# A change to a kernel

A Trainium2 kernel in raw Bass. Each change is traced through the code before it is run; then its result is given, and at the end why.

## The inputs

The reference program's inputs, by name, type and shape:

~~~text
x: float32 [8, 512, 256]
ctx_1024: float32 [8, 1024, 256]
L0_xattn_cos: float32 [1024, 32]
L0_xattn_sin: float32 [1024, 32]
L0_xattn_ln_lat_g: float32 [256]
L0_xattn_ln_lat_b: float32 [256]
L0_xattn_ln_ctx_g: float32 [256]
L0_xattn_ln_ctx_b: float32 [256]
L0_xattn_Wq: float32 [256, 1024]
L0_xattn_Wkv: float32 [256, 2048]
L0_xattn_Wo: float32 [1024, 256]
L0_xattn_bo: float32 [256]
L0_ffn_shared_up: float32 [1, 256, 1024]
L0_ffn_shared_down: float32 [1, 1024, 256]
L0_ffn_routed_up: float32 [8, 256, 1024]
L0_ffn_routed_down: float32 [8, 1024, 256]
L0_ffn_router_w: float32 [256, 8]
~~~

## The kernel

This version passes the check below. Parts that the changes do not touch are left out, as marked.

~~~python
from contextlib import ExitStack
from dataclasses import dataclass
import math
import concourse.bass as bass
from concourse import mybir
F32 = mybir.dt.float32
F32R = mybir.dt.float32r
I32 = mybir.dt.int32
ALU = mybir.AluOpType
ACT = mybir.ActivationFunctionType
AX = mybir.AxisListType
P = 128
# ... lines 13 to 16 left out
class Shapes:
    def __init__(self, x, ctx, cos, Wq, routed_up):
# ... lines 19 to 23 left out
        self.KD = self.D // P
        self.QT = self.N // P
        self.KT = self.S // P
        self.E = routed_up.shape[0]
        self.F = routed_up.shape[2]
# ... lines 29 to 39 left out
def prepare(nc, sh, es, mem, x, ctx_in, cos, sin, lat_g, lat_b, ctx_g, ctx_b, Wq, Wkv, Wo, wpack, keep):
    KD, KT, QT, PAIRS, D, N = sh.KD, sh.KT, sh.QT, sh.PAIRS, sh.D, sh.N
# ... lines 42 to 44 left out
    def sb(name, shape, at=None, dt=F32):
        if at is not None and at > free[0]:
            mem.enter_context(nc.sbuf_tensor(f"ahead_of_{name}", [P, at - free[0]], F32))
# ... lines 48 to 50 left out
        return mem.enter_context(nc.sbuf_tensor(name, shape, dt))
    def sem(name):
        return es.enter_context(nc.semaphore(name))
# ... lines 54 to 57 left out
    AT = dict(k_two=0, k_rope=2048, x_raw=4096, probs=7168, k_two_split=13312, o=15360, o6=18432, x_all=25088, v1=30224,
              whole=32272, xn_T=33296, den_sb=34320)
    trig4 = sb("trig4", [P, 2, KT, 4, HD2], AT["k_two"])
    trig = sb("trig", [P, 2, KT, HD2], AT["k_rope"])
    xfull = sb("xfull0", [P, KD, N], AT["x_raw"])
    w_raw = sb("w_raw", [P, KD, 2, sh.INNER], AT["probs"])
    ctx = sb("ctx0", [P, KT, D], AT["k_two_split"])
    full_all = sb("full0", [P, 2, KD, HS], AT["o"])
    full = [full_all[:, h] for h in range(2)]
    xt = sb("x0", [P, QT, D], AT["o6"])
    w_five = sb("w_five", [P, PAIRS - 3, 2, 2, KD, P], AT["x_all"], F32R)
    wv_raw = sb("wv_raw", [P, KD, sh.INNER], AT["v1"])
    w_two = sb("w_two", [P, 2, 2, KD, P], AT["whole"], F32R)
    xn = sb("xn0", [P, QT, D], AT["xn_T"])
    neg_half = sb("neg_half", [P, KT], AT["den_sb"])
# ... lines 73 to 75 left out
    assert free[0] <= AT["den_sb"] + N // 2
    k1_two = full_all[:].rearrange("p h k n -> p (h k n)").rearrange("p (s n) -> p s n", s=2)
    tp = [mem.enter_context(nc.psum_tensor(f"tp{i}", [P, 4, P], F32)) for i in range(8)]
# ... lines 79 to 92 left out
    raw = w_raw[:].rearrange("p k t (c n) -> p c t k n", n=P)
# ... lines 94 to 98 left out
    def rest_parts():
        for k in range(KD):
            yield raw[:, 2, :, k], w_two[:, :, 0, k], w_two[:, :, 1, k]
        for k in range(KD):
            for t in range(2):
                yield raw[:, 3:, t, k], w_five[:, :, t, 0, k], w_five[:, :, t, 1, k]
# ... lines 105 to 117 left out
        to = wpack.rearrange("c p n -> p c n")
        sp.wait_ge(s_lo, KD)
        sp.dma_start(to[:, 0:2], w_all[:].rearrange("p c t a k n -> p c (t a k n)").bitcast(F32)).then_inc(s_wout, 16)
    def copy_weights(sp, i, free, signal):
# ... lines 122 to 124 left out
        sp.dma_start(w_all[:, i].bitcast(F32), (w_two[:], w_five[:, 0])[i].bitcast(F32)).then_inc(signal, 16)
    def store_weights(sp):
        to = wpack.rearrange("c p n -> p c n")
# ... lines 128 to 147 left out
    def vector(v):
# ... lines 149 to 156 left out
        def apply(dst, src):
            for t in range(QT):
                last = v.tensor_scalar(dst[:, t], src[:, t], xmv[:, t, 0:1], xr[:, t:t + 1], ALU.subtract, ALU.mult)
# ... lines 160 to 174 left out
        for t in BY_DVE:
            v.tensor_scalar(ctx[:, t], ctx[:, t], mv[:, t, 0:1], r[:, t:t + 1], ALU.subtract, ALU.mult).then_inc(s_cnormv, 1)
        for k in range(KD):
            v.wait_ge(s_hi, k + 1)
            v.tensor_tensor(w_all[:, :, :, 1, k], raw[:, 0:2, :, k], w_all[:, :, :, 0, k].bitcast(F32), ALU.subtract).then_inc(s_lo, 1)
        v.wait_ge(s_gb, 64)
        for k in range(KD):
            v.wait_ge(s_cfull, k + 1)
            v.tensor_scalar(full[0][:, k], tp[k][:].rearrange("p a b -> p (a b)"), gb[:, 0, k:k + 1], gb[:, 1, k:k + 1],
                            ALU.mult, ALU.add).then_inc(s_cwhole, 1)
        for h in range(2):
# ... lines 186 to 189 left out
            v.tensor_tensor(ctxs[h][:, 1], full[h], ctxs[h][:, 0].bitcast(F32), ALU.subtract).then_inc(s_clo, 1)
# ... lines 191 to 196 left out
    def vector_wv(v):
        for k in range(KD):
            v.wait_ge(s_wvhi, k + 1)
            v.tensor_tensor(wv_part(1, k), wv_whole(k), wv_part(0, k).bitcast(F32), ALU.subtract).then_inc(s_wvlo, 1)
    def vector_rest(v, n, m):
        for i, (whole, high, low) in enumerate(rest_parts()):
            if n <= i < m:
                v.wait_ge(s_hirest, i + 1)
                v.tensor_tensor(low, whole, high.bitcast(F32), ALU.subtract).then_inc(s_lorest, 1)
    def vector_x(v):
        v.wait_ge(s_xrstd, 2)
        for t in range(QT):
            last = v.tensor_scalar(xt[:, t], xn[:, t], xmv[:, t, 0:1], xr[:, t:t + 1], ALU.subtract, ALU.mult)
        last.then_inc(s_xnorm, 1)
    def vector_lats(v):
        v.wait_ge(s_xfull, KD)
        v.tensor_tensor(lats[:, 1], xfull[:], lats[:, 0].bitcast(F32), ALU.subtract).then_inc(s_lats, 1)
    def tensor(pe):
        pe.wait_ge(s_const, 1)
        for n in range(2):
            pe.wait_ge(s_trig4, n + 1)
            for k in range(KT):
                last = pe.transpose(tp[4 + 2 * n + k // 4][:, k % 4], trig4[:, n, k].rearrange("p r d -> p (r d)"), ident[:])
            last.then_inc(s_tabT, 1)
        for half in range(2):
            pe.wait_ge(s_cnorm, 2 + half)
            pe.wait_ge(s_cnormv, 2 + 3 * half)
            for k in range(KD):
                for j in range(4):
                    last = pe.transpose(tp[2 * half + k][:, j], ctx[:, 4 * half + j, k * P:(k + 1) * P], ident[:])
# ... lines 227 to 229 left out
    def tensor_x(pe):
        pe.wait_ge(s_xnorm, 2)
        for k in range(KD):
            for j in range(4):
                last = pe.transpose(tp[4 + k][:, j], xt[:, j, k * P:(k + 1) * P], ident[:])
# ... lines 235 to 238 left out
    def scalar(act):
        for n, ap in enumerate((cos, sin)):
            act.dma_start(trig[:, n], ap.rearrange("(p t) d -> p t d", p=P)).then_inc(s_trig, 16)
        def table(n, dst):
            act.wait_ge(s_tabT, n + 1)
            for k in range(2):
                last = act.activation(dst[:, 512 * k:512 * k + 512], tp[4 + 2 * n + k][:].rearrange("p a b -> p (a b)"), ACT.Copy)
            last.then_inc(s_tab, 1)
        def wv_high(k):
            act.wait_ge(s_wvin, 16)
            act.activation(wv_part(0, k), wv_whole(k), ACT.Copy).then_inc(s_wvhi, 1)
        act.wait_ge(s_trig, 32)
        act.activation(trig4[:, 0], trig[:, 0].unsqueeze(2).broadcast_to((P, KT, 4, HD2)), ACT.Copy).then_inc(s_trig4, 1)
        for q, sign in ((0, -1.0), (1, 1.0)):
            last = act.activation(trig4[:, 1, :, q::2], trig[:, 1].unsqueeze(2).broadcast_to((P, KT, 2, HD2)), ACT.Copy, scale=sign)
        last.then_inc(s_trig4, 1)
        act.wait_ge(s_win, 32)
        for k in range(KD):
            act.activation(w_all[:, :, :, 0, k], raw[:, 0:2, :, k], ACT.Copy).then_inc(s_hi, 1)
# ... lines 258 to 263 left out
        for half in range(2):
            for k in range(KD):
                act.wait_ge(s_ctr, 2 * half + k + 1)
                last = scale_shift(act, ctxs[half][:, 0, k], tp[2 * half + k], 0, k)
                if half == 1:
                    last = scale_shift(act, full[half][:, k], tp[2 * half + k], 0, k)
# ... lines 270 to 272 left out
    def scalar_rest(act, n, m):
        for i, (whole, high, low) in enumerate(rest_parts()):
            if n <= i < m:
                act.wait_ge(s_wrest, 32)
                act.activation(high, whole, ACT.Copy).then_inc(s_hirest, 1)
    def scalar_x(act, k):
        act.wait_ge(s_xtr, k + 1)
        scale_shift(act, xfull[:, k], tp[4 + k], 2, k)
        scale_shift(act, lats[:, 0, k], tp[4 + k], 2, k).then_inc(s_xfull, 1)
# ... lines 282 to 285 left out
def attention(nc, sh, es, mem, prep, x, ctx_in, bo, router_w, wpack, ctxT, latT, start, xn_d, xnT, xs, den_d, rden_d, keep, e_less):
    KD, KT, QT, PAIRS, D, B, N, S, HD, E = sh.KD, sh.KT, sh.QT, sh.PAIRS, sh.D, sh.B, sh.N, sh.S, sh.HD, sh.E
    def sb(name, shape, dt=F32):
        return mem.enter_context(nc.sbuf_tensor(name, shape, dt))
    def ps(name, shape, dt=F32):
        return es.enter_context(nc.psum_tensor(name, shape, dt))
    def sem(name):
        return es.enter_context(nc.semaphore(name))
# ... lines 294 to 357 left out
    sums = sb("sums", [P, 6, N])
    p_sum, u_sb = [sums[:, 2 * i:2 * i + 2] for i in range(2)], [sums[:, 4 + i] for i in range(2)]
# ... lines 360 to 371 left out
    sizes = dict(wv=math.prod(wv.shape[1:]), ctx_all=math.prod(ctx_all.shape[1:]), lats=math.prod(lats.shape[1:]),
                 w_all=math.prod(w_all.shape[1:]), tabs=2 * S, wo=PAIRS * D, k_two=2 * S, k_rope=S, ctx_raw=QT * D, x_raw=QT * D,
                 v0=KT * 2 * P, probs=PROBS * 2 * N, k_split=4 * S, o=PAIRS * N, q_all=5 * N, sums=6 * N, x_all=2 * QT * D + QT * DW,
# ... lines 375 to 456 left out
    def sync(sp, shared_weights, first_rows):
# ... lines 458 to 465 left out
        def exchange(two=k_two, signal=s_swap):
            for q in range(4):
                sp.dma_start(two[32 * q:32 * q + 32, 1], two[32 * (q ^ 1):32 * (q ^ 1) + 32, 0]).then_inc(signal, 16)
# ... lines 469 to 472 left out
        for i in range(2):
            sp.sem_inc(s_stage[i], 16)
        sp.sem_inc(s_dena, 16)
        sp.sem_inc(s_denc, 16)
        sp.sem_inc(s_rden, 32)
# ... lines 478 to 483 left out
        def store_stage(b, kind, n, at):
# ... lines 485 to 487 left out
            elif kind == "x":
# ... lines 489 to 570 left out
    def gpsimd(pool):
        prep["gpsimd"](pool)
        def number(dst, pattern, base, per_partition):
            return pool.iota(dst, pattern=pattern, base=base, channel_multiplier=per_partition, allow_small_or_imprecise_dtypes=True)
# ... lines 575 to 605 left out
        def low_stage(kind, n, at, copied):
            pool.wait_ge(s_projout, copied)
            src = xn_T[:, n] if kind == "t" else whole[at % 2]
            pool.tensor_tensor(stage[at % 2][:, 1], src, stage[at % 2][:, 0].bitcast(F32), ALU.subtract).then_inc(s_lo, 1)
        step = [0]
        def then(b, ins):
# ... lines 612 to 614 left out
            pool.sem_inc(s_rpass, 1)
        def label_rows(b):
# ... lines 617 to 619 left out
            pool.sem_inc(s_rpass, 1)
            then(b, pool.tensor_scalar(xn_rows[:, :, D + 1], r_best[0], float(E), None, ALU.add))
        def scatter_rows(b):
            pool.wait_ge(s_rtot, b + 1)
            then(b, pool.tensor_tensor(xn_rows[:, :, D + 2], r_less[:, :, E], r_rtot, ALU.mult))
            pool.tensor_tensor(xn_rows[:, :, D + 3], r_rtot, xn_rows[:, :, D + 2], ALU.subtract).then_inc(s_rmeta, 1)
            assert step[0] == META_STEPS, step[0]
            pool.wait_ge(s_rmeta, b + 1)
            pool.sem_inc(s_rpass, 1)
            pool.wait_ge(s_ridx, b + 1)
            pool.sem_inc(s_rpass, 1)
# ... lines 631 to 634 left out
        def slot(b, p):
# ... lines 636 to 641 left out
            elif p < NORMS:
# ... lines 643 to 653 left out
    def tensor(pe):
        pe.sem_inc(s_pv, PROBS - 2)
        pe.sem_inc(s_phase, FIRST)
# ... lines 657 to 731 left out
        for at, (kind, i, n) in enumerate(FIRST_USES):
# ... lines 733 to 737 left out
            elif kind == "q":
# ... lines 739 to 754 left out
        def transpose_halves(src, k, normed, at):
            pe.wait_ge(s_normed, normed)
            pe.sem_inc(s_phase, 1)
# ... lines 758 to 789 left out
        def slot(b, p):
# ... lines 791 to 804 left out
            def rows():
                for i, (at, kind, n) in enumerate(plan(b, p)):
                    if kind not in "cxt":
                        continue
# ... lines 809 to 813 left out
                    elif kind == "x":
# ... lines 815 to 917 left out
        return dict(sums=last_sums, out=last_out, rows=last_rows, route=last_route)
    def scalar(act, split_weights):
        act.sem_inc(s_exp, 2)
        act.sem_inc(s_u, 1)
        act.sem_inc(s_dencp, 1)
        act.sem_inc(s_lgout, 1)
        def exponentiate(j):
            act.activation(probs[:, j % PROBS], scores[j % 2][:], ACT.Exp, scale=float(HD) ** -0.5).then_inc(s_exp, 1)
        def copy_k(half, src, to=kT):
            act.activation(to[:, 512 * half:512 * half + 512], proj[src][:], ACT.Copy).then_inc(s_projout, 1)
        both = proj_all[:].rearrange("p h n -> p (h n)")
        def copy_q(i, src):
            act.activation(q_split[i][:, 0], proj[src][:], ACT.Copy).then_inc(s_qhi, 1)
            act.activation(qT[:], proj[src][:], ACT.Copy).then_inc(s_projout, 1)
        def copy_queries(i):
            src = proj_all[:, :, 0:N // 2]
            act.activation(q_split[i][:, 0].rearrange("p (h n) -> p h n", h=2), src, ACT.Copy).then_inc(s_qhi, 1)
            act.activation(qT[:].rearrange("p (h n) -> p h n", h=2), src, ACT.Copy).then_inc(s_projout, 1)
        def copy_v(i, vbank, src):
            act.activation(v_nat[i][:, 2 * vbank:2 * vbank + 2].rearrange("p t n -> p (t n)"),
                           proj[src][:], ACT.Copy).then_inc(s_projout, 1)
        def copy_keys():
            act.activation(kT, both, ACT.Copy).then_inc(s_projout, 1)
        def copy_values_of(i, part):
            act.activation(v_nat[i][:, 4 * part:4 * part + 4].rearrange("p t n -> p (t n)"), both, ACT.Copy).then_inc(s_projout, 1)
        def high_k(i):
            act.activation(k_split[i][:, 0], k_rope[:], ACT.Copy).then_inc(s_khi, 1)
        prep["scalar"](act)
        for at, (kind, i, n) in enumerate(FIRST_USES):
# ... lines 947 to 952 left out
            elif kind == "q":
# ... lines 954 to 960 left out
            elif at < 4:
# ... lines 962 to 969 left out
        def to_stage(kind, n, src, at, before):
# ... lines 971 to 974 left out
            if kind == "t":
                act.activation(like(xn_T[:, n]), src, ACT.Copy)
                act.activation(like(stage[i][:, 0]), src, ACT.Copy).then_inc(s_projout, 1)
# ... lines 978 to 982 left out
        def normalize(dst, src, i, n):
            act.wait_ge(s_nshift, n)
            for t in range(QT):
                last = act.activation(dst[:, t], src[:, t], ACT.Identity, bias=n_shift[i][:, t:t + 1], scale=n_rstd[i][:, t:t + 1])
            last.then_inc(s_normed, 1)
        def copy_logits(to, n, src):
            act.wait_ge(s_lg, n)
            act.activation(logits[:, QT * to:QT * to + QT], src[:, 0:QT * E].rearrange("p (t e) -> p t e", e=E),
                           ACT.Copy).then_inc(s_lgout, 1)
        def copy_values(p):
            act.activation(u_sb[p % 2], sum_ps[:, p % 2], ACT.Copy).then_inc(s_u, 1)
        def slot(b, p):
# ... lines 995 to 1004 left out
            def evict(kinds, only=None):
                for i, (place, kind, n) in enumerate(plan(b, p)):
                    if kind not in kinds or only not in (None, place):
                        continue
# ... lines 1009 to 1012 left out
                    elif kind == "q":
# ... lines 1014 to 1016 left out
                    elif kind in "cxt":
# ... lines 1018 to 1042 left out
            act.activation(den_sb[:], sum_ps[:, before_p % 2, 0:N // 2], ACT.Copy).then_inc(s_dencp, 1)
# ... lines 1044 to 1052 left out
            if p == 2:
                act.wait_ge(s_rps, b + 1)
                ranks, counts = (sum_ps[:, before_p % 2, QT * E * n:QT * E * (n + 1)] for n in range(2))
                act.activation(r_count[:, :, 1:], counts.rearrange("p (t e) -> p e t", e=E), ACT.Copy)
                act.activation(r_rank[:].rearrange("p t e -> p (t e)"), ranks, ACT.Copy).then_inc(s_rrank, 1)
# ... lines 1058 to 1074 left out
        def last_den():
            act.wait_ge(s_den, B * PAIRS + 1)
            act.wait_ge(s_o, B * PAIRS + 2)
            act.activation(rden[:], sum_ps[:, 0], ACT.Copy).then_inc(s_last, 1)
# ... lines 1079 to 1089 left out
    def vector(v, split_weights):
        v.sem_inc(s_add, PROBS)
        v.sem_inc(s_clip, 2)
        v.sem_inc(s_o, 1)
# ... lines 1094 to 1102 left out
        def low_k(i):
            v.tensor_tensor(k_split[i][:, 1], k_rope[:], k_split[i][:, 0].bitcast(F32), ALU.subtract).then_inc(s_klo, 1)
        def low_q(i):
            v.tensor_tensor(q_split[i][:, 1], qT[:], q_split[i][:, 0].bitcast(F32), ALU.subtract).then_inc(s_qlo, 1)
# ... lines 1107 to 1142 left out
        def low_stage(kind, n, at, copied):
            v.wait_ge(s_projout, copied)
            src = xn_T[:, n] if kind == "t" else whole[at % 2]
            v.tensor_tensor(stage[at % 2][:, 1], src, stage[at % 2][:, 0].bitcast(F32), ALU.subtract).then_inc(s_lo, 1)
# ... lines 1147 to 1153 left out
        v.sem_inc(s_yev, 1)
# ... lines 1155 to 1163 left out
        def first_choice(b):
# ... lines 1165 to 1168 left out
            then(b, v.tensor_tensor(less, lg, over_e(r_mx), ALU.subtract))
# ... lines 1170 to 1195 left out
        def slot(b, p):
# ... lines 1197 to 1200 left out
            def next_moments():
                if p in (0, 3):
                    v.wait_ge(s_craw, 32 * b + (16 if p == 0 else 32))
                elif p == 1:
                    v.wait_ge(s_xraw, 16 * b + 16)
                elif p == 2:
# ... lines 1207 to 1315 left out
        return dict(sums=last_sums, out=last_out, rows=last_rows)
# ... lines 1317 to 1328 left out
class Tile:
    T: object
    c0: object
    u: int
    wu: int
# ... lines 1334 to 1344 left out
    def quarter(self):
# ... lines 1346 to 1350 left out
    def steps(self):
# ... lines 1352 to 1358 left out
def experts(nc, sh, es, mem, att, start, xn_d, xnT, xs, shared_up, shared_down, routed_up, routed_down, out, ident, logits, tables, keep):
    KD, QT, D, B, N, E, F = sh.KD, sh.QT, sh.D, sh.B, sh.N, sh.E, sh.F
    U, BIG, SMALL, QUARTER, DW = sh.U, sh.BIG, sh.SMALL, sh.QUARTER, sh.DW
    FT = F // P
# ... lines 1363 to 1370 left out
    POOL_LOW = 2 * FT
    KU = B * N // U
    def sem(name):
        return es.enter_context(nc.semaphore(name))
# ... lines 1375 to 1377 left out
    def over(size, *shapes, dt=F32):
        tensors = [mem.enter_context(nc.sbuf_tensor(name, shape, dt)) for name, shape in shapes]
        rest = size - sum(math.prod(shape[1:]) for _, shape in shapes)
        if rest:
            mem.enter_context(nc.sbuf_tensor(f"after_{shapes[-1][0]}", [P, rest], F32))
        return tensors
    W = 2 * KD * F
    AT = att["sizes"]
    up, down, raw = [None, None], [None, None], [[None, None], [None, None]]
    up[0], = over(AT["wv"], ("up0", [P, 2, KD * F]), dt=F32R)
    down[0], = over(AT["ctx_all"], ("down0", [P, 2, KD * F]), dt=F32R)
    raw[0][0], = over(AT["lats"], ("raw00", [P, KD * F]))
    raw[0][1], = over(AT["w_all"], ("raw01", [P, KD * F]))
    xT1, = over(AT["tabs"], ("xT1", [P, 2, KD, N]), dt=F32R)
    acc2, acc3 = over(AT["wo"], ("acc2", [P, QT, D]), ("acc3", [P, QT, D]))
    xT0, = over(AT["k_two"], ("xT0", [P, 2, KD, N]), dt=F32R)
    hid = over(AT["k_rope"], ("hid0", [P, N]), ("hid1", [P, N]))
    hid_split = over(AT["ctx_raw"], ("hid_split0", [P, 2, N]), dt=F32R) + over(AT["x_raw"], ("hid_split1", [P, 2, N]), dt=F32R)
    hid_split += over(AT["v0"], ("hid_split2", [P, 2, N]), ("hid_split3", [P, 2, N]), dt=F32R)
    raw[1] = over(AT["probs"], ("raw10", [P, KD * F]), ("raw11", [P, KD * F]))
# ... lines 1398 to 1404 stand in the diff
    acc4, = over(AT["whole"], ("acc4", [P, QT, D]))
    acc5, = over(AT["xn_T"], ("acc5", [P, QT, D]))
    xT = [xT0, xT1]
    acc = [t[:] for t in (acc0, acc1, acc2, acc3, acc4, acc5)]
    ACCS = len(acc)
    out_rows = out[0:B * N].rearrange("(b p t) d -> b p t d", b=B, p=P)
    scores, sum_ps, proj = att["psum"]
    used = [0, 0]
    def routing(shape, n=0):
        size = math.prod(shape)
        ap = raw[1][n][:, used[n]:used[n] + size]
        used[n] += size
        assert used[n] <= KD * F
        if len(shape) == 1:
            return ap
        return ap.rearrange("p (a b) -> p a b", b=shape[1])
# ... lines 1421 to 1445 left out
    tp = [bank[:].rearrange("p (t c) -> p t c", c=P) for bank in proj]
# ... lines 1447 to 1458 left out
    s_rawup, s_rawdown = [sem(f"f_rawup{i}") for i in range(2)], [sem(f"f_rawdown{i}") for i in range(2)]
    s_part = [sem(f"f_part{i}") for i in range(2)]
    s_rows = [sem(f"f_rows{i}") for i in range(2)]
    s_whi, s_wlo = sem("f_whi"), sem("f_wlo")
    s_tr = sem("f_tr")
    s_xhi, s_xlo = sem("f_xhi"), sem("f_xlo")
    s_up = sem("f_up")
# ... lines 1466 to 1472 left out
    def shared(b):
        return Tile(T=b, c0=FT * b, u=b % 2, wu=0, yv=b, batch=b, parts=b // 2)
    PAIR = FT + FT // 2
    def big(k):
        return Tile(T=k * 2 + HEAD, c0=k * PAIR + FT * HEAD, u=1, wu=1, r=k * 2, k=k, no=k, yv=k + HEAD)
    def quarter(k):
        return Tile(T=k * 2 + (HEAD + 1), c0=k * PAIR + FT * (HEAD + 1), u=0, wu=0, w=P, r=k * 2 + 1, k=k, no=k + (BIG + SMALL))
    def more(j):
        r = 2 * QUARTER + j
        return Tile(T=HEAD + r, c0=FT * HEAD + PAIR * QUARTER + FT * j, u=1 - r % 2, wu=1 - r % 2, r=r, k=r // 2, no=QUARTER + j,
                    yv=HEAD + QUARTER + j)
    def small(k, i):
        r, u = 2 * QUARTER + TAIL + i, 1 - (2 * QUARTER + TAIL + i) % 2
        return Tile(T=k * 2 + (HEAD + r), c0=k * FT + (FT * (HEAD + TAIL) + PAIR * QUARTER + 4 * i), u=u, wu=u, w=N // 2,
                    r=k * 2 + r, k=k + r // 2, no=k * 2 + (BIG + i))
    STEPS = FT * (HEAD + TAIL) + PAIR * QUARTER + 4 * SMALL
    def late():
        return Tile(T=HEAD + ROUTED, c0=STEPS, u=0, wu=0, r=ROUTED, k=ROUTED // 2, yv=HEAD + BIG, batch=B - 1, parts=(HEAD + 1) // 2)
    def weights_of(t):
        return t.k + (1 if t.u == 0 else 0)
    def tiles(eng, body):
        first = [shared(b) for b in range(HEAD)] + [big(0), quarter(0)]
        for b in range(HEAD):
            body(*first[b:b + 3])
        with eng.Fori(0, QUARTER - 1) as k:
            body(big(k), quarter(k), big(k + 1))
            body(quarter(k), big(k + 1), quarter(k + 1))
        mid = [big(QUARTER - 1), quarter(QUARTER - 1)] + [more(j) for j in range(TAIL)] + [small(0, 0), small(0, 1)]
        for n in range(len(mid) - 2):
            body(*mid[n:n + 3])
        with eng.Fori(0, SMALL // 2 - 1) as k:
            body(small(k, 0), small(k, 1), small(k + 1, 0))
            body(small(k, 1), small(k + 1, 0), small(k + 1, 1))
        last = [small(SMALL // 2 - 1, 0), small(SMALL // 2 - 1, 1), late(), None, None]
        for n in range(3):
            body(*last[n:n + 3])
    def hidden_width(t):
        return 2 * t.w if t.half else t.w
    def own_address(t):
        return not t.half and t.batch is None and not (isinstance(t.r, int) and t.r > 2 * QUARTER)
    def own_weights(t):
        return t is not None and t.r is not None
    assert TAIL % 2 == 1 and SMALL % 2 == 0 and HEAD % 2 == 1 and LATE == 1 and ACCS < B <= 2 * ACCS and N == 4 * P
    def loaders(sp):
        def load_up(i, ap):
            sp.dma_start(raw[i][0][:].rearrange("p (k f) -> p k f", k=KD), ap.rearrange("(k p) f -> p k f", p=P)).then_inc(s_rawup[i], 16)
        def load_down(i, ap):
            sp.dma_start(raw[i][1][:].rearrange("p (c n) -> p c n", n=D), ap.rearrange("(c p) n -> p c n", p=P)).then_inc(s_rawdown[i], 16)
        def load_part(b, i):
            sp.dma_start(xT[i][:].rearrange("p a k n -> p (a k n)").bitcast(F32), xnT[b]).then_inc(s_part[i], 16)
        def load_acc(b):
            sp.dma_start(acc[b % ACCS], start[b].rearrange("(p t) d -> p t d", p=P)).then_inc(s_acc[b], 16)
        return load_up, load_down, load_part, load_acc
    def shared_weights(sp):
        load_up, load_down, _, _ = loaders(sp)
        load_up(0, shared_up[0])
        load_down(0, shared_down[0])
    def first_rows(sp):
        _, _, load_part, _ = loaders(sp)
        for i in range(2):
            load_part(i, i)
    def split_shared(which, eng, n):
# ... lines 1535 to 1538 left out
        whole, to = raw[0][m][:, 512 * q:512 * q + 1024], (up, down)[m][0]
        high, low = to[:, 0, 512 * q:512 * q + 1024], to[:, 1, 512 * q:512 * q + 1024]
        if which == "high":
            if c % 4 == 0:
                eng.wait_ge((s_rawup, s_rawdown)[m][0], 16)
            eng.activation(high, whole, ACT.Copy).then_inc(s_whi, 2)
        else:
            eng.wait_ge(s_whi, c + 2)
            eng.tensor_tensor(low, whole, high.bitcast(F32), ALU.subtract).then_inc(s_wlo, 2)
    def sync(sp, finish):
        load_up, load_down, load_part, load_acc = loaders(sp)
        def expert(t):
            return sp.value_load(tile_ei[0:1, bass.ds(t.no, 1)], min_val=0, max_val=E - 1)
        def row_of(t):
            return sp.value_load(tile_at[0:1, bass.ds(t.no, 1)], min_val=0, max_val=(SPARE if t.half else SPARE - 4) * U)
# ... lines 1554 to 1564 left out
        for b in range(HEAD - 2):
            sp.wait_ge(s_up, FT * (b + 1))
# ... lines 1567 to 1577 left out
            if b == 2:
                sp.wait_ge(s_table, 1)
                sp.wait_ge(s_wlo, FT)
                for t in (big(0), quarter(0)):
                    e = expert(t)
                    load_up(t.wu, routed_up[e])
                    load_down(t.wu, routed_down[e])
            if b > 0:
                store(b - 1)
            if b == 2:
                sp.wait_ge(s_out, 16 * (b + 0))
                for n in range(ACCS, HEAD):
                    load_acc(n)
                sp.dma_start(out_rows[B - 1], start[B - 1].rearrange("(p t) d -> p t d", p=P)).then_inc(s_out, 16)
        store(HEAD - 3)
        sp.wait_ge(s_scatall, 1)
        for e in range(E):
            at = sp.value_load(pad_at[0:1, e:e + 1], min_val=0, max_val=(SPARE - 1) * U)
            sp.dma_start(xs[bass.ds(at, sh.ZERO * P)].rearrange("(p t) d -> p t d", p=P),
                         keep["zero"][:].unsqueeze(1).broadcast_to((P, sh.ZERO, DW))).then_inc(s_pad, 16)
        sp.wait_ge(s_pad, 16 * E)
        for t in (big(0), quarter(0)):
            load_rows(row_of(t), t)
# ... lines 1601 to 1612 stand in the diff
        with sp.Fori(0, QUARTER - 1) as k:
            refill(big(k), big(k + 1))
            refill(quarter(k), quarter(k + 1))
        mid = [big(QUARTER - 1), quarter(QUARTER - 1)] + [more(j) for j in range(TAIL)] + [small(0, 0), small(0, 1)]
        for n in range(len(mid) - 2):
            refill(mid[n], mid[n + 2])
        with sp.Fori(0, SMALL // 2 - 1) as k:
            for i in range(2):
                refill(small(k, i), small(k + 1, i))
        sp.wait_ge(s_wlo, FT * ROUTED - FT // 2)
        load_up(0, shared_up[0])
        sp.wait_ge(s_wlo, FT * ROUTED)
        load_down(0, shared_down[0])
        sp.wait_ge(s_up, STEPS - 4)
        load_part(B - 1, 0)
        sp.wait_ge(s_back, 64 * BIG + 32 * SMALL + 16 * QUARTER)
        sp.dma_start(acc[(B - 1) % ACCS], out_rows[B - 1]).then_inc(s_acc[B - 1], 16)
# ... lines 1630 to 1639 left out
    def gpsimd(pool, tail):
        def constants():
# ... lines 1642 to 1645 left out
            def number(dst, pattern, base=0, per_partition=0):
                return pool.iota(dst, pattern=pattern, base=base, channel_multiplier=per_partition, allow_small_or_imprecise_dtypes=True)
# ... lines 1648 to 1656 left out
        for s in range(POOL_LOW):
            pool.wait_ge(s_hhi, s + 1)
            pool.tensor_tensor(hid_split[s % 4][:, 1], hid[s % 2][:], hid_split[s % 4][:, 0].bitcast(F32),
                               ALU.subtract).then_inc(s_hlo, 1)
# ... lines 1661 to 1677 left out
        pool.sem_inc(s_scatall, 1)
        pool.sem_inc(s_free, 2)
        pool.wait_ge(s_out, 16 * B)
        landed = 0
        def give_back(t, landed):
# ... lines 1683 to 1691 left out
            pool.sem_inc(s_free, 1)
            return landed
        for k in range(QUARTER):
            landed = give_back(big(k), landed)
            landed = give_back(quarter(k), landed)
        for j in range(TAIL):
            landed = give_back(more(j), landed)
        for j in range(SMALL):
            landed = give_back(small(j // 2, j % 2), landed)
    def tensor(pe, tail):
        def rank_rows():
            for name in ("projout", "yev", "lgout"):
                pe.wait_ge(*done[name])
            pe.wait_ge(s_const, 1)
            pe.wait_ge(s_both, 1)
            for bank, m in zip(rank_ps, (tri, all_ones)):
                last = pe.matmul(bank, m, both.rearrange("p t e -> p (t e)"), start=True, stop=True)
            last.then_inc(s_rm, 1)
        def up_product(t, f):
            read = t.c0 + (f - 3)
            if not isinstance(read, int) or read > 0:
                pe.wait_ge(s_hhi, read)
# ... lines 1714 to 1719 stand in the diff
                        last = pe.matmul(to, up[t.wu][:, wp, k * F + g * P:k * F + (g + 1) * P],
                                         xT[t.u][:, xp, k, 0:t.w], start=n == 0, stop=n == 3 * KD - 1)
                        n += 1
            last.then_inc(s_up, 1)
        def down_product(t, f):
            pe.wait_ge(s_hlo, t.c0 + (f + 1))
            if f == 0:
                if not isinstance(t.T, int) or t.T > 0:
                    pe.wait_ge(s_y, t.T)
                if own_weights(t):
                    pe.wait_ge(s_wlo, t.r * FT + 2 * FT)
                elif t.batch == 0:
                    pe.wait_ge(s_wlo, FT)
                    pe.wait_ge(*done["u"])
                    pe.wait_ge(*done["last"])
            hs = hid_split[f % 4]
            for h in range(2 if t.half else 1):
                g = 2 * f + h if t.half else f
                for q in range(t.q):
# ... lines 1739 to 1741 left out
                    for n, (hpart, wp) in enumerate(((0, 0), (1, 0), (0, 1))):
                        last = pe.matmul(yp[:, q], hs[:, hpart, at:at + P], down[t.wu][:, wp, g * D:(g + 1) * D],
                                         start=g == 0 and n == 0 and q % 2 == 0, stop=g == FT - 1 and n == 2, skip_group_check=True)
            last.then_inc(s_dn, 1)
        def transpose_rows(t):
# ... lines 1747 to 1749 left out
            else:
                pe.wait_ge(s_xlo, t.r)
            for kd in range(KD):
                for q in range(t.q):
                    to = tp[0][:, t.q * kd + q] if t.half else tp[kd][:, q]
                    last = pe.transpose(to, rows[t.u][:, q, kd * P:(kd + 1) * P], ident[:])
            last.then_inc(s_tr, 1)
        pe.wait_ge(*done["exp"])
        pe.wait_ge(s_wlo, FT // 2)
# ... lines 1759 to 1761 left out
        tail["sums"]()
        def body(t, n, m):
            rows_next = n is not None and n.parts is None
            if rows_next and t.half and not t.quarter:
                transpose_rows(n)
            for f in range(2, t.steps):
                up_product(t, f)
                down_product(t, f - 2)
                if t.batch == 0 and f == 3:
                    tail["out"]()
                if t.batch == 0 and f == 6:
                    tail["rows"]()
                if t.batch == 1 and f == 6:
                    rank_rows()
                if f == 3 and rows_next and not t.half:
                    transpose_rows(n)
            if rows_next and n.quarter:
                transpose_rows(m)
            if rows_next:
# ... lines 1781 to 1787 stand in the diff
                    up_product(n, f)
                down_product(t, t.steps - 2 + f)
                if t.batch == 0 and f == 0:
                    tail["route"]()
        tiles(pe, body)
    def scalar(act, tail):
        def high_weights(u, wu, c, wide):
            n, q = c // 4, c % 4
            act.activation((up, down)[n][wu][:, 0, 512 * q:512 * (q + wide)], raw[u][n][:, 512 * q:512 * (q + wide)],
                           ACT.Copy).then_inc(s_whi, wide)
        def hidden(s, f, wide=N):
            act.wait_ge(s_up, s + 1)
            act.activation(hid[f % 2][:, 0:wide], hp[f % 4][:, 0:wide], ACT.Gelu)
            act.activation(hid_split[f % 4][:, 0, 0:wide], hp[f % 4][:, 0:wide], ACT.Gelu).then_inc(s_hhi, 1)
        for name in ("klo", "craw", "xraw", "v0"):
            act.wait_ge(*done[name])
        for f in range(2):
            hidden(f, f)
        tail["values"]()
        tail["den"]()
        def body(t, n, m):
            wide = 2 if t.half else 1
            for f in range(2, t.steps + (2 if n is not None else 0)):
                s = t.c0 + f
                act.wait_ge(s_hlo, t.c0 + (f - 1))
                if not isinstance(s, int) or s > 3:
                    act.wait_ge(s_dn, t.c0 + (f - 3))
                hidden(s, f, hidden_width(t if f < t.steps else n))
                if t.batch == 0 and f == 5:
                    tail["norm"]()
                if t.batch == 0 and f == 6:
                    tail["rows"]()
                if t.batch == 0 and f == 8:
                    tail["logits"]()
                if t.batch == 0 and f == 9:
                    act.wait_ge(s_maxed, 1)
                    act.activation(probs, probs, ACT.Exp).then_inc(s_re, 1)
                c = (f - 2) * wide
                if c < FT // 2 and own_weights(n):
                    if c == 0:
                        act.wait_ge(s_dn, t.c0)
                        if isinstance(n.r, int) and n.r == 0:
# ... lines 1830 to 1836 stand in the diff
                    high_weights(m.u, m.wu, c - FT // 2, wide)
            if t.batch is None:
                act.wait_ge(s_dn, t.c0 + t.steps)
                if t.k is not None and not t.half and not isinstance(t.r, int) and t.u == 1:
                    for s_at, n_at in done["stage"]:
                        act.wait_ge(s_at, n_at)
                act.wait_ge(s_free, t.r + 1)
                act.wait_ge(s_dest, t.r + 1)
                for q in range(min(t.q, QT // 2)):
                    last = act.activation(y_sb[t.u][:, q], yp[:, q], ACT.Copy, scale=weight[t.u][:, q:q + 1])
                last.then_inc(s_y, 1)
        tiles(act, body)
    def vector(v, tail):
        step = [0]
        def then(ins):
            step[0] += 1
            ins.then_inc(s_r, 1)
            v.wait_ge(s_r, step[0])
        def low_weights(u, wu, c, wide, at):
            n, q = c // 4, c % 4
            v.wait_ge(s_whi, at + (c + wide))
            dst = (up, down)[n][wu]
            v.tensor_tensor(dst[:, 1, 512 * q:512 * (q + wide)], raw[u][n][:, 512 * q:512 * (q + wide)],
                            dst[:, 0, 512 * q:512 * (q + wide)].bitcast(F32), ALU.subtract).then_inc(s_wlo, wide)
        def hidden(s, f, wide=N):
            v.wait_ge(s_hhi, s + 1)
            v.tensor_tensor(hid_split[f % 4][:, 1, 0:wide], hid[f % 2][:, 0:wide], hid_split[f % 4][:, 0, 0:wide].bitcast(F32),
                            ALU.subtract).then_inc(s_hlo, 1)
        def over_e(ap):
            return ap.unsqueeze(2).broadcast_to((P, NT, E))
        def shared_sum(t):
            v.wait_ge(s_dn, t.c0 + t.steps)
            v.wait_ge(s_acc[t.batch], 16)
            h = QT // 2
            to = acc[t.batch % ACCS]
            v.tensor_tensor(to[:, 0:h], yp[:, 0:h], to[:, 0:h], ALU.add).then_inc(s_y, 1)
            v.tensor_tensor(to[:, h:], yp[:, h:], to[:, h:], ALU.add).then_inc(s_yv, 1)
        tail["sums"]()
        tail["out"]()
        tail["rows"]()
        v.wait_ge(*done["lgout"])
        v.wait_ge(*done["pv"])
        then(v.tensor_reduce(mx, logits[:], AX.X, ALU.max))
        v.tensor_tensor(probs, logits[:], over_e(mx), ALU.subtract).then_inc(s_maxed, 1)
# ... lines 1881 to 1898 left out
        v.tensor_tensor(meta[:, :, 3], gate[0][:], gate[1][:], ALU.subtract)
# ... lines 1900 to 1906 left out
        then(v.tensor_tensor(count[:, 1:E], run[:, 1:E, NT - 1], run[:, 0:E - 1, NT - 1], ALU.subtract))
        v.tensor_copy(base[:, 0:1], next_rows[:, 0:1])
        then(v.tensor_tensor(base[:, 1:E], next_rows[:, 1:E], run[:, 0:E - 1, NT - 1], ALU.subtract))
        def steps_below(dst, to, n):
            then(v.tensor_tensor(many[:, :, 0:n], count.unsqueeze(2).broadcast_to((P, E, n)), to, ALU.is_gt))
            then(v.tensor_reduce(dst, many[:, :, 0:n], AX.X, ALU.add))
        def scan(dst, src):
            then(v.tensor_tensor_scan(dst, ones_e[:, 0:E], src, 0.0, ALU.mult, ALU.add))
        then(v.tensor_tensor(run, run, counts_et, ALU.subtract))
# ... lines 1916 to 1925 left out
        for s in range(POOL_LOW, 2 * FT + 2):
# ... lines 1927 to 1929 left out
        def first_of(at, end, src):
            scan(end, src)
            then(v.tensor_tensor(at, end, src, ALU.subtract))
        def limited(dst, at, src, room):
            then(v.tensor_scalar(dst, at, -1.0, float(room), ALU.mult, ALU.add))
            then(v.scalar_tensor_tensor(dst, dst, 0.0, src, ALU.max, ALU.min))
# ... lines 1936 to 1946 left out
        def tables(part):
            if part == 0:
                then(v.tensor_tensor(count, count, next_rows, ALU.add))
                v.tensor_copy(pad_at[:], count)
                then(v.tensor_tensor(count, count, region, ALU.subtract))
# ... lines 1952 to 1963 left out
            if part == 2:
# ... lines 1965 to 1968 left out
                then(v.tensor_tensor(single_a, single_a, q_at, ALU.subtract))
# ... lines 1970 to 1974 left out
            if part == 4:
# ... lines 1976 to 1982 left out
                then(v.tensor_scalar(tile_at[:], tile_u[:], float(U), None, ALU.mult))
                then(v.tensor_scalar(tile_e[:], tile_e[:], float(E), float(E - 1), ALU.add, ALU.min))
                then(v.tensor_copy(tile_ei[:], tile_e[:]))
                v.sem_inc(s_table, 1)
        def split_rows(n, t):
            if n.half:
                whole = [tp[0][:, 0:KD * n.q].rearrange("p (k q) c -> p k (q c)", k=KD)]
                parts = [(xT[n.u][:, 0, :, 0:n.w], xT[n.u][:, 1, :, 0:n.w])]
            else:
                whole = [bank.rearrange("p a b -> p (a b)") for bank in tp]
                parts = [(xT[n.u][:, 0, k], xT[n.u][:, 1, k]) for k in range(KD)]
            return whole, parts
        def high_rows(n, t):
            v.wait_ge(s_tr, n.r + 1)
            v.wait_ge(s_up, t.c0)
            whole, parts = split_rows(n, t)
# ... lines 1999 to 2004 stand in the diff
            last = v.tensor_tensor(parts[i][1], whole[i], parts[i][0].bitcast(F32), ALU.subtract)
            if i == len(parts) - 1:
                last.then_inc(s_xlo, 1)
        def address(n):
            q = n.q
            v.wait_ge(s_free, n.r + 1)
            mine, first, second, more = (rows[n.u][:, 0:q, D + c] for c in range(4))
            v.scalar_tensor_tensor(aside[:, 0:q], mine, 0.0, spare[:, 0:q], ALU.is_equal, ALU.mult)
            v.scalar_tensor_tensor(chosen[:, 0:q], first, tile_e[:, bass.ds(n.no, 1)], more, ALU.is_equal, ALU.mult).then_inc(s_addr, 1)
            v.wait_ge(s_addr, n.r + 1)
            v.scalar_tensor_tensor(dest[n.u][:, 0:q], mine, -1.0, aside[:, 0:q], ALU.add, ALU.add)
            v.tensor_tensor(weight[n.u][:, 0:q], chosen[:, 0:q], second, ALU.add).then_inc(s_dest, 1)
        def weighed(t):
            h = QT // 2
            v.wait_ge(s_dn, t.c0 + t.steps)
            v.wait_ge(s_dest, t.r + 1)
            v.tensor_tensor(y_sb[t.u][:, h:], yp[:, h:], weight[t.u][:, h:].unsqueeze(2).broadcast_to((P, h, D)), ALU.mult).then_inc(s_yv, 1)
        def body(t, n, m):
            wide = 2 if t.half else 1
            if isinstance(t.T, int) and t.T in (0, 1):
                return
            for f in range(2, t.steps + (2 if n is not None else 0)):
                if t.batch is None and not t.half and f == t.steps + 1:
                    weighed(t)
                if n is not None and n.quarter and f == t.steps:
                    high_rows(m, n)
                    for i in range(KD):
                        low_rows(m, n, i)
                hidden(t.c0 + f, f, hidden_width(t if f < t.steps else n))
                if own_address(t) and f == 4:
                    address(t)
                if t.batch is not None and f == t.steps + 1:
                    shared_sum(t)
# ... lines 2038 to 2044 stand in the diff
                if rows_next and not n.half and f in (5, 6):
                    low_rows(n, t, f - 5)
# ... lines 2047 to 2053 stand in the diff
            if n is None:
                shared_sum(t)
        tiles(v, body)
    return dict(sync=sync, gpsimd=gpsimd, tensor=tensor, scalar=scalar, vector=vector, shared_weights=shared_weights,
                first_rows=first_rows, split_shared=split_shared)
def build(nc, x, ctx_1024, cos, sin, lat_g, lat_b, ctx_g, ctx_b, Wq, Wkv, Wo, bo,
          shared_up, shared_down, routed_up, routed_down, router_w, out):
    sh = Shapes(x, ctx_1024, cos, Wq, routed_up)
    KD, PAIRS, B, N, D = sh.KD, sh.PAIRS, sh.B, sh.N, sh.D
    def dram(name, shape):
        return nc.dram_tensor(name, shape, F32, kind="Internal").ap()
    wpack = dram("wpack", (PAIRS, P, 2 * 2 * KD * P))
    ctxT = dram("ctx_parts", (B, P, 2 * KD * sh.S))
    latT = dram("lat_parts", (B, P, 2 * KD * N))
    start = dram("result_start", (B, N, D))
    xn_d = dram("normed", (2, N, D))
    xnT = dram("normedT", (B, P, 2 * KD * N))
# ... lines 2071 to 2073 left out
    with ExitStack() as es:
        def sb(name, shape, dt=F32):
            return es.enter_context(nc.sbuf_tensor(name, shape, dt))
# ... lines 2077 to 2081 left out
        with ExitStack() as mem:
            def sb1(name, shape, dt=F32):
                return mem.enter_context(nc.sbuf_tensor(name, shape, dt))
# ... lines 2085 to 2091 left out
        ffn = experts(nc, sh, es, mem, att, start, xn_d, xnT, xs, shared_up, shared_down, routed_up, routed_down, out, ident, logits, tables, keep)
# ... lines 2093 to 2112 left out
def kernel(**inputs):
# ... lines 2114 to 2122 left out
    B, N, D = inputs["x"].shape
# ... lines 2124 to 2127 left out
~~~

## The check

Each version is built for the chip and then run in the instruction-level simulator with its race detector on. The run must end, and the outputs must be finite and agree with the reference within bounds. A version can fail by a data race, a semaphore race, a deadlock, NaN or inf, wrong values, a read of memory that it has not written, or a refusal by the build. The simulator fills memory that was never written with NaN and refuses most reads of bytes that still belong to an earlier tile. The race detector takes semaphore waits and drains, with what follows from them, as order. Queue order serves between TensorE's matmuls and transposes, except in the row-tile case below; on another engine it does not order a compute instruction's write after an earlier compute instruction's read, whatever the distance. It also counts as data races, when nothing orders them, two engines on one PSUM bank and 32-partition quadrant, reads included; two matmuls from different row tiles of one tiling mode into one bank and quadrant; and two Pool instructions in which different Q7 cores both read or both write the same 16 partitions, the cores being counted from each operand's start partition. A wait on an engine's compute instruction covers its earlier compute instructions. Most reads of SBUF or PSUM bytes last written under another tensor's name are refused, padding included.

## Change 1, to the kernel above

~~~diff
--- before.py
+++ after.py
@@ -1398,7 +1398,7 @@
     up[1], = over(AT["k_split"], ("up1", [P, 2, KD * F]), dt=F32R)
     down[1], = over(AT["o"], ("down1", [P, 2, KD * F]), dt=F32R)
     rows = over(AT["q_all"], ("rows0", [P, QT, DW]), ("rows1", [P, QT, DW]))
-    over(AT["sums"], ("idle0", [P, 1]))
+    x_whole, = over(AT["sums"], ("x_whole", [P, KD, P]))
     over(AT["x_all"], ("idle1", [P, 1]))
     y_sb = over(AT["stage"], ("y_sb0", [P, QT, D]), ("y_sb1", [P, QT, D]))
     acc0, acc1 = over(AT["v1"], ("acc0", [P, QT, D]), ("acc1", [P, QT, D]))
@@ -1601,12 +1601,20 @@
         for b in range(HEAD - 2, HEAD):
             store(b)
         def refill(t, to):
-            sp.wait_ge(s_wlo, t.r * FT + (FT + FT // 2))
-            e = expert(to)
-            at = row_of(to)
-            load_up(to.wu, routed_up[e])
-            sp.wait_ge(s_wlo, t.r * FT + 2 * FT)
-            load_down(to.wu, routed_down[e])
+            if t.quarter:
+                sp.wait_ge(s_wlo, t.r * FT + 2 * FT)
+                e = expert(to)
+                at = row_of(to)
+                load_down(to.wu, routed_down[e])
+                sp.wait_ge(s_up, t.c0 + t.steps)
+                load_up(to.wu, routed_up[e])
+            else:
+                sp.wait_ge(s_wlo, t.r * FT + (FT + FT // 2))
+                e = expert(to)
+                at = row_of(to)
+                load_up(to.wu, routed_up[e])
+                sp.wait_ge(s_wlo, t.r * FT + 2 * FT)
+                load_down(to.wu, routed_down[e])
             sp.wait_ge(s_tr, t.r + 1)
             sp.wait_ge(s_dest, t.r + 1)
             load_rows(at, to)
@@ -1714,6 +1722,11 @@
             for h in range(2 if t.half else 1):
                 g = 2 * f + h if t.half else f
                 to = hp[f % 4][:, t.w * h:t.w * h + t.w]
+                if t.quarter:
+                    for k in range(KD):
+                        last = pe.matmul(to, raw[t.wu][0][:, k * F + g * P:k * F + (g + 1) * P], x_whole[:, k],
+                                         start=k == 0, stop=k == KD - 1)
+                    continue
                 n = 0
                 for k in range(KD):
                     for wp, xp in ((0, 0), (0, 1), (1, 0)):
@@ -1781,7 +1794,9 @@
                 pe.wait_ge(s_xlo, n.r + 1)
             elif n is not None:
                 pe.wait_ge(s_part[n.u], 16 * n.parts + 16)
-            if own_weights(n):
+            if own_weights(n) and n.quarter:
+                pe.wait_ge(s_rawup[n.u], weights_of(n) * 16 + 16)
+            elif own_weights(n):
                 pe.wait_ge(s_wlo, n.r * FT + (FT + FT // 2))
             for f in range(2):
                 if n is not None:
@@ -1830,7 +1845,9 @@
                             act.wait_ge(*done["proj"])
                         act.wait_ge(s_rawdown[n.u], weights_of(n) * 16 + 16)
                     high_weights(n.u, n.wu, c + FT // 2, wide)
-                if c >= FT // 2 and own_weights(m):
+                if c == FT // 2 and own_weights(m) and m.quarter:
+                    act.sem_inc(s_whi, FT // 2)
+                if c >= FT // 2 and own_weights(m) and not m.quarter:
                     if c == FT // 2:
                         act.wait_ge(s_up, t.c0 + t.steps)
                         act.wait_ge(s_rawup[m.u], weights_of(m) * 16 + 16)
@@ -1999,6 +2016,11 @@
             for src, (high, _) in zip(whole, parts):
                 last = v.tensor_copy(high, src)
             last.then_inc(s_xhi, 1)
+        def whole_rows(n, t):
+            v.wait_ge(s_tr, n.r + 1)
+            v.wait_ge(s_up, t.c0)
+            v.sem_inc(s_xhi, 1)
+            v.tensor_copy(x_whole[:], tp[0][:, 0:KD]).then_inc(s_xlo, 1)
         def low_rows(n, t, i):
             whole, parts = split_rows(n, t)
             v.wait_ge(s_xhi, n.r + 1)
@@ -2038,7 +2060,9 @@
                 if t.batch == 2 and f - 2 < 5:
                     tables(f - 2)
                 rows_next = n is not None and n.parts is None and not t.quarter
-                if rows_next and f == (2 if t.half else 4):
+                if rows_next and n.quarter and f == 4:
+                    whole_rows(n, t)
+                elif rows_next and f == (2 if t.half else 4):
                     high_rows(n, t)
                     if n.half:
                         low_rows(n, t, 0)
@@ -2047,7 +2071,9 @@
                 c = (f - 2) * wide
                 if c < FT // 2 and own_weights(n):
                     low_weights(n.u, n.wu, c + FT // 2, wide, n.r * FT + FT)
-                if c >= FT // 2 and own_weights(m):
+                if c == FT // 2 and own_weights(m) and m.quarter:
+                    v.sem_inc(s_wlo, FT // 2)
+                if c >= FT // 2 and own_weights(m) and not m.quarter:
                     low_weights(m.u, m.wu, c - FT // 2, wide, m.r * FT + FT)
                 if n is not None and n.parts is None and not own_address(n) and f == t.steps + 1:
                     address(n)
~~~

### Trace

1. The hunks, in order.
   - `experts` allocation: `idle0` over `AT["sums"]` becomes `x_whole` `[P, KD, P]`, F32.
   - `refill` (SP): for a quarter tile the down load comes first, after `s_wlo`; the up load comes after `s_up`.
   - `up_product` (PE): a quarter multiplies `raw[t.wu][0]` by `x_whole` into `hp[f % 4]`, KD matmuls per `g`.
   - PE body: before a quarter's first up products the wait is on `s_rawup[n.u]` and no longer on `s_wlo`.
   - ACT body: for `m.quarter` the up `high_weights` are replaced by `act.sem_inc(s_whi, FT // 2)` at `c == FT // 2`.
   - DVE: new `whole_rows`, with a bare `s_xhi` increment and a copy from `tp[0]` to `x_whole` that raises `s_xlo`.
   - DVE body: `whole_rows` is called at `f == 4` for `n.quarter`.
   - DVE body: for `m.quarter` the up `low_weights` are replaced by `v.sem_inc(s_wlo, FT // 2)`.

2. Sizes. Prep transposes into `tp[2 * half + k]` and `tp[4 + k]` of eight banks, which fits KD = 2, so D = 256. The splits walk `512 * q` with four `q` per tensor, so KD*F = 2048, F = 1024 and FT = 8. `x_whole` takes KD*P = 256 of `sums`' 6*512 = 3072 elements, and `over` pads the rest. `PAIR = FT + FT // 2` gives a quarter four steps, and `up_product` with `g = 2 * f + h` then covers g = 0..7. Space closes.

3. Are the new operands legal and written? `raw00` and `x_whole` are both F32 in SBUF, with output in a PSUM bank. `raw[0][0][:, k*F+g*P ...]` matches the `(k f)` layout of `load_up`. The half-tile transpose puts kd into `tp[0][:, t.q*kd+q]`, which with q = 1 is `tp[0][:, kd]`; the copy reads `tp[0][:, 0:KD]`. `tensor_copy` on DVE may read PSUM and write SBUF. The writer of `x_whole` is that copy, and PE waits `s_xlo >= n.r + 1` before it reads.

4. Can `x_whole` be overwritten while read? For quarter(k) the copy waits `s_up >= t.c0` with t = big(k). That count includes every up product of quarter(k-1), whose steps end at big(k).c0. The next transpose into `tp`, for big(k+1), waits `s_xlo >= t.r` = 2k+2, which is the quarter's copy. Both directions are held.

5. Does `s_rawup` count right? The shared load gives 16 and quarter(0) gives 32; `weights_of(quarter(0))` is 1, so the wait is 32. A middle k gives 16(k+2) on both sides. After the last quarter, `refill` loads more(1), whose `weights_of` is QUARTER+1: wait 16(QUARTER+2), matching one shared load, QUARTER quarter loads and its own. Raw up is rewritten only after `s_up >= t.c0 + t.steps`, the quarter's last up product.

6. Can the new SP order hang? `s_wlo >= t.r*FT + 2*FT` is reached in body(big(k), quarter(k), ...), when the quarter's down half is split. `s_up` then needs only PE to finish quarter(k), whose up weights landed earlier. The up load for quarter(k+1) is needed only near the end of body(big(k+1)). No cycle appears.

7. Now the bare increment on ACT. Take t = quarter(k-1), n = big(k), m = quarter(k); `wide` is 2, so f = 2, 3, 4, 5 give c = 0, 2, 4, 6. With A = n.r*8+8, the down half of n takes `s_whi` from A+4: the c = 0 activation brings A+6, the c = 2 activation A+8. Then at f = 4, `act.sem_inc(s_whi, FT // 2)` adds 4. DVE at c = 2 waits `s_whi >= at + (c + wide)` with c+4 passed in, that is A+8.

8. Is the increment held until the c = 2 activation is complete? A semaphore operation is done by the sequencer, and the Trainium skill's PSUM page says that a sequencer instruction waits only for earlier ones to be dispatched, not to complete. ACT's waits at f = 4 are `s_hlo >= t.c0 + 3`, `s_dn >= t.c0 + 1` and `s_up >= t.c0 + 5`. The first shows DVE's `hidden` of f = 2, which precedes DVE's wait for the c = 2 activation. The second and third concern PE, whose printed waits for those products (`s_hhi`, `s_hlo`) reach no further than earlier hidden steps. None follows from ACT's c = 2 activation, issued at the end of f = 3. So from A+6 the bare 4 can bring A+10, and DVE's wait for A+8 can pass without the activation whose output it reads.

9. Is the first trip different? With t = shared(HEAD-1), n = big(0), m = quarter(0), `wide` is 1: c = 3 at f = 5, the increment at f = 6. ACT's wait there is `s_hlo >= t.c0 + 5`, DVE's `hidden` of f = 4. The c = 3 activation is again uncovered, and DVE waits for 16 while 15+4 can meet it. The trouble is therefore there from the first quarter.

10. `v.sem_inc(s_wlo, FT // 2)` has the same shape. At f = 4 in the loop DVE has waited only for `s_hhi >= t.c0 + 5`. ACT's instruction behind that follows `s_hlo >= t.c0 + 3`, which precedes the c = 2 `low_weights` of f = 3. PE waits `s_wlo >= t.r * FT + 2 * FT` for big(k)'s down weights: (value after c = 0) 8r+14, plus 4, passes 8r+16 with the last low part unfinished. SP's `refill` of big(k) uses the same threshold before it overwrites the raw down weights.

11. Is `v.sem_inc(s_xhi, 1)` a third case? The previous increment, from big's `high_rows`, is waited for by `low_rows` with `s_xhi >= n.r + 1` on the same queue before the next tile's `whole_rows`. Here nothing is outstanding, so this one is sound.

12. Weighing. Layout, counts of totals, buffer reuse and the SP order hold. The two bare increments replace increments that were carried by completing instructions, and each stands right behind uncompleted increments of the same semaphore that another engine is waiting on. The detector orders by waits and drains, and it should find that different increments can meet the `s_whi` wait on the first quarter, with `s_wlo` after it. The data race on the high and low parts follows from the same gap, so it ranks second. The forecast is a semaphore race.

Verdict before the run: it fails with a semaphore race (chance of passing: 9 in 100).

### Result

The version failed with a semaphore race.

~~~text
SemaphoreRace: Activation (I-9954) increments semaphore 236:f_whi from 16 to 20 and is not ordered after DVE (I-12327)'s wait for it >= 15, which can be met by Activation (I-9942) (incremented it to 15) and also by this update: on hardware the wait may pass after either.
~~~

## Trying a fix

Steps 7 to 9 found it: I-9954 is `act.sem_inc(s_whi, FT // 2)`, and DVE's wait for 15 is big(0)'s `c == 2` wait (8 + 6 + 1). The bare increment needs a wait for the counted ones; so does step 10's `s_wlo` twin.

~~~diff
--- before.py
+++ after.py
@@ -1847,4 +1847,5 @@
                     high_weights(n.u, n.wu, c + FT // 2, wide)
                 if c == FT // 2 and own_weights(m) and m.quarter:
+                    act.wait_ge(s_whi, n.r * FT + 2 * FT)
                     act.sem_inc(s_whi, FT // 2)
                 if c >= FT // 2 and own_weights(m) and not m.quarter:
@@ -2073,4 +2074,5 @@
                     low_weights(n.u, n.wu, c + FT // 2, wide, n.r * FT + FT)
                 if c == FT // 2 and own_weights(m) and m.quarter:
+                    v.wait_ge(s_wlo, n.r * FT + 2 * FT)
                     v.sem_inc(s_wlo, FT // 2)
                 if c >= FT // 2 and own_weights(m) and not m.quarter:
~~~

Each bare increment now follows the completion of every increment that earlier waits count: 16 for big(0), 16k + 16 for big(k). Both totals are reached by instructions already issued, so neither wait can hang, and later counts are unchanged. The bare `s_xhi` has nothing outstanding. What remains is a fault that the first one hid, such as the handover of `sums` to `x_whole` or the direct reads of the raw weights; passing is more likely. Chance of passing: 82 in 100.

The patched version passed the check.

The pass confirms both waits as far as the checker sees, the `s_wlo` twin included; neither hunk was run alone, and the patched version was not run on a chip. The patch cures the fault: each count moves only once every increment due before it has landed. ACT and DVE now each wait there for their own last split. The change itself is kept whole, and the check reports no other fault.

## Why change 1 failed

The rule is the one that the message applies: an increment that a wait did not count but that could also meet it must be ordered after that wait, or after the increments that the wait counted. The Trainium skill's PSUM page adds that an update attached to an engine instruction fires on its completion, while a sequencer increment waits only for dispatch.

Before the change every count on `s_whi` and `s_wlo` for these tiles rode on the split instruction itself, so it could not run ahead of the data. On a chip DVE could have read high parts not yet written (not run).

The trace in hindsight. Steps 7 to 9 decided it. Step 8's list of PE waits is incomplete: printed waits on `s_y`, `s_wlo` and `s_xlo` also stand before those products. They reach only work of earlier bodies, so its conclusion holds. Step 9 singled out the wait for 16; the message reports the one for 15, through the same gap, which step 9's `s_hlo` bound also leaves open. Step 10's "only" is too strong: at f = 3 DVE has also waited for `s_whi` to reach 8r+16. That wait shows at most ACT's `c == 2` activation complete and not DVE's own low part, so step 10's conclusion holds.

Step 10's second fault, on `s_wlo`, was not reached by the failing run; the patched version holds that increment behind a wait, so no run shows it by itself. The pass agrees with steps 2 to 6 on space, reuse, load counts and SP order as far as the checker sees.

Step 11's finding that `v.sem_inc(s_xhi, 1)` is sound agrees with the pass, since the patched version keeps that bare increment; the printed `s_xhi` wait in `low_rows` supports it. Step 5's more(1) leans on values not printed, since more(1) needs TAIL of at least 3; with TAIL = 1, small(0, 0) has the same r and count.

To carry over. When a change removes instructions that carried increments and makes up the count with a bare `sem_inc`, check that the sequencer has waited past every consumer of the earlier increments still pending on that semaphore, or for those increments themselves, or has passed an explicit drain of its engine behind them; otherwise the bare count can stand in for an unfinished instruction.
